# A change to a kernel

A Trainium2 kernel in raw Bass. Each change is traced through the code before it is run; then its result is given, and at the end why.

## The inputs

From the reference program:

~~~python
kernel_name = 'mk_xattn_ffn_d2_seqx_r4_46dfd6'
~~~

The reference program's inputs, by name, type and shape:

~~~text
x: float32 [2, 1024, 256]
ctx_768: float32 [2, 77, 192]
L0_xattn_Wq: float32 [256, 1024]
L0_xattn_Wk: float32 [192, 1024]
L0_xattn_Wv: float32 [192, 1024]
L0_xattn_Wo: float32 [1024, 256]
L0_xattn_bo: float32 [256]
L0_xattn_q_down: float32 [256, 32]
L0_xattn_q_up: float32 [32, 1024]
L0_xattn_q_alpha: float32 [1]
L0_xattn_k_down: float32 [192, 32]
L0_xattn_k_up: float32 [32, 1024]
L0_xattn_k_alpha: float32 [1]
L0_xattn_v_down: float32 [192, 32]
L0_xattn_v_up: float32 [32, 1024]
L0_xattn_v_alpha: float32 [1]
L0_xattn_o_down: float32 [1024, 32]
L0_xattn_o_up: float32 [32, 256]
L0_xattn_o_alpha: float32 [1]
L0_xattn_Wk_ipa: float32 [192, 1024]
L0_xattn_Wv_ipa: float32 [192, 1024]
L0_ffn_Wr1: float32 [256, 64]
L0_ffn_br1: float32 [64]
L0_ffn_Wr2: float32 [64, 8]
L0_ffn_br2: float32 [8]
L0_ffn_Ws1: float32 [256, 1024]
L0_ffn_bs1: float32 [1024]
L0_ffn_Ws2: float32 [1024, 256]
L0_ffn_bs2: float32 [256]
L0_ffn_We1: float32 [8, 256, 1024]
L0_ffn_be1: float32 [8, 1024]
L0_ffn_We2: float32 [8, 1024, 256]
L0_ffn_be2: float32 [8, 256]
L1_xattn_Wq: float32 [256, 256]
L1_xattn_bq: float32 [256]
L1_xattn_Wk: float32 [256, 192]
L1_xattn_bk: float32 [256]
L1_xattn_Wv: float32 [256, 192]
L1_xattn_bv: float32 [256]
L1_xattn_Wo: float32 [256, 256]
L1_xattn_bo: float32 [256]
L1_ffn_router_w: float32 [256, 8]
L1_ffn_w_in: float32 [8, 256, 256]
L1_ffn_b_in: float32 [8, 256]
L1_ffn_w_out: float32 [8, 256, 256]
L1_ffn_b_out: float32 [8, 256]
~~~

## The kernel

This version passes the check below. Parts that the changes do not touch are left out, as marked.

~~~python
import math
from contextlib import ExitStack
import concourse.bass as bass
from concourse import mybir
FP = mybir.dt.float32
FR = mybir.dt.float32r
I32 = mybir.dt.int32
ALU = mybir.AluOpType
ACT = mybir.ActivationFunctionType
AX = mybir.AxisListType
P = 128
NB, SEQ, D = 2, 1024, 256
TOK = NB * SEQ
NT = TOK // P
DK = D // P
KEYS, IPA, DC = 77, 4, 192
CP, CK = 96, 2
RANK = 32
E, TOPK = 8, 2
TOKEN, GATE, ROW = D, D + 1, D + 2
ST = 256
# ... lines 22 to 27 left out
LOW = 32
SPLIT = LOW + 1
class Layer:
    def __init__(self, n, heads, dh, segments, lora, hid, shared, func):
        self.n, self.heads, self.dh, self.segments = n, heads, dh, segments
        self.lora, self.hid, self.shared, self.func = lora, hid, shared, func
        self.scale = dh ** -0.5
        self.by_head = len(segments) == 1
        self.hp = P // dh
        self.groups = heads // self.hp
        self.n_g = self.hp * KEYS
        self.cols = heads * KEYS
        self.chunks = -(-self.cols // P)
# ... lines 41 to 43 left out
        self.c0 = [g * self.n_g // P for g in range(self.groups)]
# ... lines 45 to 47 left out
        self.tiles = ROUTED + self.sh_tiles
LAYERS = [
# ... lines 50 to 54 left out
class Stage:
    def __init__(self, sync, tensor, gpsimd, vector, scalar, evacuated):
        self.sync, self.tensor, self.gpsimd, self.vector, self.scalar = sync, tensor, gpsimd, vector, scalar
        self.evacuated = evacuated
# ... lines 59 to 84 left out
def wait(eng, sem, value):
    if not isinstance(value, int) or value > 0:
        eng.wait_ge(sem, value)
# ... lines 88 to 97 left out
        self.s_x, self.s_c, self.s_st = sem("prep_x_loaded"), sem("prep_const"), sem("prep_stats")
        self.s_zf = sem("prep_zero_tile")
    def load(self, sp):
        sp.dma_start(self.g.X[:], self.x.rearrange("(t p) d -> p t d", p=P)).then_inc(self.s_x, 16)
    def zero_slots(self, sp):
        rows = self.g.xs.rearrange("(a p) d -> p a d", p=P)
        sp.wait_ge(self.s_zf, 3)
        for a in range(0, rows.shape[1], 2):
            sp.dma_start(rows[:, a:a + 2, :], self.g.zero[:]).then_inc(self.g.s_zeroed, 16)
        for acc in self.g.acc[1:]:
            rows = acc[0:TOK].rearrange("(a p) d -> p a d", p=P)
            for a in range(0, NT, 2):
                sp.dma_start(rows[:, a:a + 2, :], self.g.zero[:, :, 0:D]).then_inc(self.g.s_zeroed, 16)
    def constants(self, pool):
        g, gp = self.g, self.nc.gpsimd
        gp.memset(g.ident[:], 0.0).then_inc(self.s_c, 1)
        gp.memset(g.before[:], 1.0).then_inc(self.s_c, 1)
        gp.memset(g.ones[:], 1.0).then_inc(self.s_c, 1)
        pool.wait_ge(self.s_c, 3)
        gp.affine_select(out=g.ident[:], in_=g.ident[:], compare_op=ALU.not_equal, fill=1.0,
                         base=0, pattern=[[-1, P]], channel_multiplier=1).then_inc(self.s_c, 1)
        gp.affine_select(out=g.before[:], in_=g.before[:], compare_op=ALU.is_gt, fill=0.0,
                         base=0, pattern=[[1, P]], channel_multiplier=-1).then_inc(self.s_c, 1)
        gp.iota(g.iota_e[:], pattern=[[0, NT], [1, E]], base=0, channel_multiplier=0,
                allow_small_or_imprecise_dtypes=True).then_inc(self.s_c, 1)
        gp.iota(g.iota_thr[:], pattern=[[0, E], [P, TOK // P]], base=0, channel_multiplier=0,
                allow_small_or_imprecise_dtypes=True).then_inc(self.s_c, 1)
        gp.iota(g.iota_tile[:], pattern=[[1, ROUTED], [0, E]], base=0, channel_multiplier=0,
                allow_small_or_imprecise_dtypes=True).then_inc(self.s_c, 1)
        gp.memset(g.zero[:, :, 0:D], 0.0).then_inc(self.s_zf, 1)
        gp.memset(g.zero[:, :, GATE:ROW], 0.0).then_inc(self.s_zf, 1)
        gp.iota(g.zero[:, :, TOKEN:GATE], pattern=[[0, 2], [1, 1]], base=TOK, channel_multiplier=1,
                allow_small_or_imprecise_dtypes=True).then_inc(self.s_zf, 1)
    def ones(self, dve):
        dve.wait_ge(self.s_c, 8)
        self.nc.vector.tensor_copy(self.g.ones_r[:], self.g.ones[:]).then_inc(self.s_st, 1)
    def tile_statistics(self, dve, t):
        if t == 0:
            dve.wait_ge(self.s_x, 16)
        self.nc.vector.bn_stats(self.g.stats[:, t, :], self.g.X[:, t, :]).then_inc(self.s_st, 1)
    def statistics(self, dve):
        g, v = self.g, self.nc.vector
        dve.wait_ge(self.s_st, 1 + NT)
        for t in range(NT):
            last = v.bn_aggr(g.mv[:, t, :], g.stats[:, t, :])
        last.then_inc(self.s_st, 1)
        dve.wait_ge(self.s_st, 2 + NT)
# ... lines 145 to 147 left out
        self.s_v, self.s_q, self.s_r = sem(tag + "_var_eps"), sem(tag + "_sqrt"), sem(tag + "_chain")
    def act(self, act):
        act.wait_ge(self.s_v, 1)
        self.nc.scalar.activation(self.g.sq[:], self.g.ve[:], ACT.Sqrt).then_inc(self.s_q, 1)
    def dve(self, dve):
        g, v, s_r = self.g, self.nc.vector, self.s_r
        v.tensor_scalar(g.ve[:], g.mv[:, :, 1], EPS, None, ALU.add).then_inc(self.s_v, 1)
        dve.wait_ge(self.s_q, 1)
        v.reciprocal(g.rstd[:], g.sq[:]).then_inc(s_r, 1)
        dve.wait_ge(s_r, 1)
        v.tensor_tensor(g.sq[:], g.rstd[:], g.rstd[:], ALU.mult).then_inc(s_r, 1)
        dve.wait_ge(s_r, 2)
        v.tensor_tensor(g.sq[:], g.sq[:], g.ve[:], ALU.mult).then_inc(s_r, 1)
        dve.wait_ge(s_r, 3)
        v.tensor_scalar(g.sq[:], g.sq[:], -0.5, 1.5, ALU.mult, ALU.add).then_inc(s_r, 1)
        dve.wait_ge(s_r, 4)
        v.tensor_tensor(g.rstd[:], g.rstd[:], g.sq[:], ALU.mult).then_inc(s_r, 1)
        dve.wait_ge(s_r, 5)
def first_setup(nc, ctx, own, g, L, w, sem, prepare):
    T = f"as{L.n}_"
    deviation = InverseDeviation(nc, g, sem, T + "ln")
    s_c, s_w = sem(T + "context_loaded"), [sem(f"{T}wk_wv_loaded{i}") for i in range(2)]
    s_q, s_lq = sem(T + "wq_wo_loaded"), sem(T + "low_rank_loaded")
    s_mask, s_zero, s_al = sem(T + "context_masked"), sem(T + "zeroed"), sem(T + "alpha")
    s_lk, s_low = sem(T + "ctx_lora"), sem(T + "ctx_lora_copied")
    s_ch, s_cl = sem(T + "context_high"), sem(T + "context_low")
    s_wh, s_wl = sem(T + "wk_wv_high"), sem(T + "wk_wv_low")
    s_kv, s_bh, s_bl = sem(T + "kv"), sem(T + "block_diagonal_high"), sem(T + "block_diagonal_low")
    s_u, s_us, s_uh, s_ul = sem(T + "low_rank"), sem(T + "wq_wo_sum"), sem(T + "wq_wo_high"), sem(T + "wq_wo_low")
    s_a, s_ahi, s_alo = sem(T + "a"), sem(T + "a_high"), sem(T + "a_low")
    s_b, s_bhi, s_blo = sem(T + "b"), sem(T + "b_high"), sem(T + "b_low")
    G, n, hp, dh = L.groups, L.n_g, L.hp, L.dh
    HD = L.heads * dh
    NC = 2 * CK
    JB = NB * KEYS
    org = KEYS - IPA
    with ExitStack() as staged:
        raw = [staged.enter_context(nc.sbuf_tensor(T + name, [P, NC, HD], FP)) for name in ("wk", "wv")]
        rh, rl = (staged.enter_context(nc.sbuf_tensor(T + name, [P, 1, 2, NC, P], FR)) for name in ("wh0", "wl0"))
    g.Bh[L.n], g.Bl[L.n] = (own.enter_context(nc.sbuf_tensor(f"{name}{L.n}", [P, NB, L.chunks, D], FR)) for name in ("B_high", "B_low"))
    sb = lambda name, shape, dt=FP: ctx.enter_context(nc.sbuf_tensor(T + name, shape, dt))
    pb = lambda name, shape: ctx.enter_context(nc.psum_tensor(T + name, shape, FP))
    wh, wl = (rh, sb("wh1", [P, 1, 2, NC, P], FR)), (rl, sb("wl1", [P, 1, 2, NC, P], FR))
    c, ci = sb("ctx", [CP, CK, NB, KEYS]), sb("ctx_ipa", [CP, CK, NB, KEYS])
    ch, cl = sb("ctx_high", [P, 1 + NC, JB], FR), sb("ctx_low", [P, 1 + NC, JB], FR)
    low = sb("low", [P, 2, JB])
    wq, wo, bo = sb("wq", [P, G, D]), sb("wo", [P, G, D]), sb("bo", [1, D])
    qh, ql = sb("qh", [P, 2, D], FR), sb("ql", [P, 2, D], FR)
    oh, ol = sb("oh", [P, G, D], FR), sb("ol", [P, G, D], FR)
    kd, vd = sb("kd", [CP, CK, RANK]), sb("vd", [CP, CK, RANK])
    qu, qd, od, ou = sb("qu", [RANK, HD]), sb("qd", [RANK, D]), sb("od", [RANK, HD]), sb("ou", [RANK, D])
    al, head0 = sb("al", [RANK, 4]), sb("head0", [1, P])
    kh, kl = sb("kh", [P, 2, NB, n], FR), sb("kl", [P, 2, NB, n], FR)
    vh, vl = sb("vh", [P, NB, sum(L.win)], FR), sb("vl", [P, NB, sum(L.win)], FR)
    ps_kv = pb("ps_kv", [P, 2, 2, 256])
    ps_u = pb("ps_u", [P, 2, 512])
    ps_a = pb("ps_a", [P, 2, 512])
    ps_b = pb("ps_b", [P, 2, 2, D])
    Ah, Al, Bh, Bl = g.Ah[L.n], g.Al[L.n], g.Bh[L.n], g.Bl[L.n]
    base = [sum(L.win[:gi]) for gi in range(G)]
    off = [base[gi] + gi * n - P * L.c0[gi] for gi in range(G)]
    b_items = [(b, c0, min(2, L.chunks - c0)) for b in range(NB) for c0 in range(0, L.chunks, 2)]
# ... lines 210 to 213 left out
    keys = lambda gi: slice(gi * n, (gi + 1) * n)
    def diagonal(gi, ks, vs):
        for hh in range(hp):
# ... lines 217 to 219 left out
    def sync(sp):
        for dst, src in small:
            sp.dma_start(dst[:], src).then_inc(s_c, 16)
        for i, s in enumerate(s_w):
            half = slice(i * HD // 2, (i + 1) * HD // 2)
            for dst, src in zip(raw, (w["wk"], w["wv"])):
                sp.dma_start(dst[:, :, half], src[:, :, half]).then_inc(s, 16)
            if i == 0:
                for dst, src in ranks:
                    sp.dma_start(dst[:], src).then_inc(s_lq, 16)
                for dst, src in outer:
                    sp.dma_start(dst[:], src).then_inc(s_q, 16)
        prepare.load(sp)
        prepare.zero_slots(sp)
    def tensor(pe):
        def keys_values(gi):
            pe.wait_ge(s_wl, 2 * (gi + 1))
            wait(pe, s_bl, gi - 1)
            for i in range(2):
                for k in range(NC):
                    j = k + 1 if k else i
                    last = product(nc, ps_kv[:, gi % 2, i, 0:JB], (wh[gi % 2][:, 0, i, k, :], wl[gi % 2][:, 0, i, k, :]),
                                   (ch[:, j, :], cl[:, j, :]), k == 0, k == NC - 1)
            last.then_inc(s_kv, 1)
        pe.wait_ge(s_c, 16 * len(small))
        pe.wait_ge(s_mask, 3)
        for i, down in enumerate((kd, vd)):
# ... lines 247 to 252 left out
        for gi in range(G):
# ... lines 254 to 268 left out
        for i, (b, c0, nch) in enumerate(b_items):
            wait(pe, s_blo, i - 1)
            for k in range(c0, c0 + nch):
# ... lines 272 to 275 left out
                for gi in over:
                    v0 = base[gi] + (k - L.c0[gi]) * P
# ... lines 278 to 280 left out
    def gpsimd(pool):
        gp = nc.gpsimd
        for zeros in (kh, kl, vh, vl):
            gp.memset(zeros[:].bitcast(FP), 0.0).then_inc(s_zero, 1)
        prepare.constants(pool)
        first = L.segments[0][1]
        gp.memset(head0[:, 0:first], 1.0).then_inc(s_zero, 1)
        gp.memset(head0[:, first:], 0.0).then_inc(s_zero, 1)
        for gi in range(G):
# ... lines 290 to 293 left out
    def vector(dve):
        v = nc.vector
        for zeros in (ch, cl):
# ... lines 297 to 309 left out
        for j, src in ((0, c[:, 0]), (1, c[:, 0]), (2, c[:, 1])):
# ... lines 311 to 322 left out
        tiles = 0
        for gi in range(G):
# ... lines 325 to 343 left out
        for i, (b, k, nch) in enumerate(b_items):
            dve.wait_ge(s_bhi, i + 1)
            v.tensor_tensor(Bl[:, b, k:k + nch, :], ps_b[:, i % 2, 0:nch, :], Bh[:, b, k:k + nch, :], ALU.subtract).then_inc(s_blo, 1)
    def scalar(act):
        a = nc.scalar
        def high_w(gi):
            if gi % (G // 2) == 0:
                act.wait_ge(s_w[gi // (G // 2)], 32)
            wait(act, s_kv, gi - 1)
            for i in range(2):
                a.copy(wh[gi % 2][:, 0, i], raw[i][:, :, cols(gi)]).then_inc(s_wh, 1)
        def high_diagonal(gi):
            act.wait_ge(s_kv, gi + 1)
            wait(act, s_a, DK * (gi - 1))
            if gi == 0:
                act.wait_ge(s_zero, 6)
# ... lines 360 to 362 left out
        act.wait_ge(s_mask, 3)
        for j, src in ((0, c[:, 0]), (1, c[:, 0]), (2, c[:, 1])):
            a.copy(ch[0:CP, j], src.rearrange("p b j -> p (b j)"))
        a.copy(ch[0:CP, 3:], ci[:].rearrange("p k b j -> p k (b j)")).then_inc(s_ch, 1)
        act.wait_ge(s_al, 1)
        for i in range(2):
            act.wait_ge(s_lk, i + 1)
            a.activation(low[CP:P, i], ps_u[0:RANK, i, 0:JB], ACT.Copy, scale=al[:, 1 + i:2 + i]).then_inc(s_low, 1)
            act.wait_ge(s_low, i + 1)
            a.copy(ch[CP:P, i], low[CP:P, i]).then_inc(s_ch, 1)
# ... lines 373 to 375 left out
        for gi in range(G):
            for r, (src, dst) in enumerate(((wq, qh[:, gi % 2]), (wo, oh[:, gi]))):
                act.wait_ge(s_us, 2 * gi + r + 1)
                if r == 0:
                    wait(act, s_a, DK * (gi - 1))
                a.copy(dst, src[:, gi, :]).then_inc(s_uh, 1)
            if gi + 2 < G:
                high_w(gi + 2)
            if gi + 1 < G:
                high_diagonal(gi + 1)
            for k in range(DK):
                act.wait_ge(s_a, DK * gi + k + 1)
                a.copy(Ah[:, :, k, keys(gi)], ps_a[:, k, 0:NB * n].rearrange("p (b j) -> p b j", b=NB)).then_inc(s_ahi, 1)
        deviation.act(act)
        for i, (b, k, nch) in enumerate(b_items):
# ... lines 391 to 645 stand in the diff
    s_s, s_mx, s_sub, s_exp = sem(T + "scores"), sem(T + "max"), sem(T + "shifted"), sem(T + "exp")
    s_sum, s_inv, s_pn = sem(T + "sum"), sem(T + "inverse"), sem(T + "probs")
    s_pt, s_phi, s_plo = sem(T + "probs_transposed"), sem(T + "probs_high"), sem(T + "probs_low")
    s_o, s_res, s_bn, s_pad, s_aggr = sem(T + "out"), sem(T + "residual"), sem(T + "bn"), sem(T + "pad"), sem(T + "aggr")
    H, NS, CH = L.heads, len(L.segments), L.chunks
    sb = lambda name, shape, dt=FP: ctx.enter_context(nc.sbuf_tensor(T + name, shape, dt))
    pb = lambda name, shape: ctx.enter_context(nc.psum_tensor(T + name, shape, FP))
    xn = sb("xn", [P, 2, D])
    xh, xl = sb("xh", [P, 2, DK, P], FR), sb("xl", [P, 2, DK, P], FR)
    sm = sb("sm", [P, L.cols])
    pr = sb("pr", [P, 2, L.pad])
    mx, su, inv = sb("mx", [P, H, NS]), sb("su", [P, H, NS]), sb("inv", [P, H, NS])
    ph, pl = sb("ph", [P, CH, P], FR), sb("pl", [P, CH, P], FR)
    ps_x = pb("ps_x", [P, 512])
    NS2 = 2 if L.by_head else 1
    ps_s = pb("ps_s", [P, NS2, 512 * (-(-L.cols // 512))])
    ps_p = pb("ps_p", [P, 512 * (-(-L.pad // 512))])
    ps_o = pb("ps_o", [P, 512])
    NK, HB = L.banks, H // L.banks
    banked = [ps_s[:, i].rearrange("p (b x) -> p b x", b=NK)[:, :, 0:L.cols // NK] for i in range(NS2)]
    scores_of = [a.rearrange("p b (h j) -> p b h j", j=KEYS) for a in banked]
    shifted = sm[:, :].rearrange("p (b h j) -> p b h j", b=NK, j=KEYS)
    maxima = mx[:].rearrange("p (b h) s -> p b h s", b=NK)
    probs_t = ps_p[:, 0:L.pad].rearrange("p (c t) -> p c t", t=P)
    Ah, Al, Bh, Bl = g.Ah[L.n], g.Al[L.n], g.Bh[L.n], g.Bl[L.n]
    parts = (slice(0, 4), slice(4, CH))
# ... lines 672 to 841 left out
def allocate(nc, ctx, sem):
    sb = lambda name, shape, dt=FP: ctx.enter_context(nc.sbuf_tensor(name, shape, dt))
    g = Shared()
    g.X = sb("X", [P, NT, D])
    g.stats, g.mv = sb("stats", [P, NT, 6]), sb("mean_var", [P, NT, 2])
    g.ve, g.sq, g.rstd = sb("var_eps", [P, NT]), sb("deviation", [P, NT]), sb("rstd", [P, NT])
    g.ident, g.before, g.ones = sb("ident", [P, P]), sb("before", [P, P]), sb("ones", [P, P])
# ... lines 849 to 851 left out
    g.zero = sb("zero", [P, 2, ROW])
    g.iota_tile = sb("iota_tile", [P, ROUTED, E])
    g.xs = nc.dram_tensor("slots_in", [SLOTS, ROW], FP, kind="Internal").ap()
    g.acc = [nc.dram_tensor(f"accumulated{a}", [TOK + P, D], FP, kind="Internal").ap() for a in range(ST // P)]
    g.Ah, g.Al, g.Bh, g.Bl = {}, {}, {}, {}
    return g
def attention_operands(nc, ctx, g, L):
    sb = lambda name, shape: ctx.enter_context(nc.sbuf_tensor(f"{name}{L.n}", shape, FR))
    g.Ah[L.n], g.Al[L.n] = sb("A_high", [P, NB, DK, L.cols]), sb("A_low", [P, NB, DK, L.cols])
    if not L.lora:
        g.Bh[L.n], g.Bl[L.n] = sb("B_high", [P, NB, L.chunks, D]), sb("B_low", [P, NB, L.chunks, D])
        g.row = sb("row", [P, NB, L.cols])
class Chain:
    def __init__(self, nc, sem, T):
        self.nc, self.sem, self.done = nc, sem(T + "chain"), 0
# ... lines 867 to 871 left out
        v, src, to, d = self.nc.vector, bufs[0], 1, 1
# ... lines 873 to 896 left out
class Dense:
    CT = 4
    def __init__(self, nc, ctx, g, L, w, sem):
        self.nc, self.g, self.L, self.w, self.sem = nc, g, L, w, sem
        T = self.T = "d_"
        sb = lambda name, shape, dt=FP: ctx.enter_context(nc.sbuf_tensor(T + name, shape, dt))
        self.NC, self.NE, self.W = NT // self.CT, E, DK * L.hid
        C = self.CT * P
# ... lines 905 to 914 left out
    def load(self, sp, e):
        q = e % 2
        wait(sp, self.s_w1l, e - 1)
        sp.dma_start(self.w1s[:, q, :], self.w["w1"][e]).then_inc(self.s_w1d[q], 16)
        wait(sp, self.s_w2l, e - 1)
        sp.dma_start(self.w2s[:, q, :], self.w["w2"][e]).then_inc(self.s_w2d[q], 16)
        wait(sp, self.s_h, self.L.m1 * self.NC * (e - 1))
        sp.dma_start(self.b1s[:, q, :], self.w["b1"][e]).then_inc(self.s_b1d[q], 16)
# ... lines 923 to 936 left out
    def prepare(self):
        nc, g, sem, T, CT, NC = self.nc, self.g, self.sem, self.T, self.CT, self.NC
        C = CT * P
        xh, xl, ex = self.xh, self.xl, self.ex
        deviation = InverseDeviation(nc, g, sem, T + "ln")
        s_w, s_rh, s_rl = sem(T + "router_loaded"), sem(T + "router_high"), sem(T + "router_low")
        s_xn, s_t = sem(T + "xn"), sem(T + "transposed")
        s_xh, s_xl = sem(T + "x_high"), sem(T + "x_low")
        s_r, s_rc, s_lg, s_mx, s_sh = (sem(T + n) for n in ("logits_t", "logits_t_copied", "logits", "max", "shifted"))
# ... lines 946 to 1034 left out
        nc, g, L, sem, T, CT, NC = self.nc, self.g, self.L, self.sem, self.T, self.CT, self.NC
# ... lines 1036 to 1197 left out
class Route:
# ... lines 1199 to 1226 left out
    CT, RH = 4, D // 4
    def staging(self, nc):
        T, CT, RH = self.T, self.CT, self.RH
# ... lines 1230 to 1236 left out
    def sync(self, sp):
        w = self.w
        for dst, src in ((self.r1[:], w["r1"]), (self.rb1[:], w["rb1"]), (self.r2[:], w["r2"]),
                         (self.rb2[:, 0, :], w["rb2"].to_broadcast([P, E]))):
            sp.dma_start(dst, src).then_inc(self.s_w, 16)
# ... lines 1242 to 1402 left out
def experts(nc, ctx, g, m, L, w, sem, router, idle, early):
# ... lines 1404 to 1439 left out
    S = L.sh_tiles
    ROWS = ST // P
# ... lines 1442 to 1503 left out
    def sync(sp):
        def load_w1(e, u, q):
            sp.dma_start(w1s[:, q, :], w["w1"][e].rearrange("a p n -> p (a n)")).then_inc(s_w1d[q], 16)
        def load_w2(e, u, q):
            sp.dma_start(w2s[:, q, :], w["w2"][e].rearrange("a p n -> p (a n)")).then_inc(s_w2d[q], 16)
        def step(j, q):
            static = isinstance(j, int)
            if not static or j < J:
                e = expert(sp, j, False)
                wait(sp, s_w1l, unit(j) - 1)
                load_w1(e, unit(j), 1 - q)
                wait(sp, s_xlo, j - 1)
                if static and j == S:
                    for half in m.s_sc:
                        sp.wait_ge(half, 16 * TOPK * NT // 2)
                if rows_of(j) == 1:
                    r0 = PAIRS * ST + (j - FIRST) * P
                    sp.dma_start(xin[:, q, 0, :], g.xs[r0:r0 + P, :]).then_inc(s_xl[q], 16)
                else:
                    rows = g.xs.rearrange("(j a p) d -> j p a d", p=P, a=ROWS)
                    rows = rows[j - S] if static else rows[bass.ds(j - S, 1)].rearrange("j p a d -> p (j a) d")
                    sp.dma_start(xin[:, q], rows).then_inc(s_xl[q], 16)
            if not static or S < j <= J:
                e = expert(sp, j - 1, False)
                wait(sp, s_w2l, unit(j - 1) - 1)
                load_w2(e, unit(j - 1), q)
        router.sync(sp)
        load_w1(slice(E, E + 1), 0, 0)
        load_w2(slice(E, E + 1), 0, 0)
        sp.dma_start(b1s[:], w["b1"].rearrange("e p m -> p e m")).then_inc(s_b1, 16)
        sp.dma_start(b2s[:], w["b2"].rearrange("(a e) d -> a e d", a=1).to_broadcast([P, NE, D])).then_inc(s_b2, 16)
        sp.wait_ge(router.s_eid, 1)
        step(S, S % 2)
        early.load(sp)
        steps(sp, step, S + 1, J + 1, (S + 3, FIRST - 1))
    def tensor(pe):
        def make(shared):
            def step(j, q):
                static = isinstance(j, int)
                if not static or j + 1 < J:
# ... lines 1544 to 1551 left out
                    for k in range(DK):
                        for a in range(rows_of(j + 1)):
                            ks = slice(k * P, (k + 1) * P)
                            src = m.xn[:, ROWS * (j + 1) + a, ks] if direct else xin[:, 1 - q, a, ks]
                            last = nc.tensor.transpose(ps_x[:, 1 - q, k, a * P:(a + 1) * P], src, g.ident[:])
                    last.then_inc(s_tr, 1)
                if not static or 0 <= j < J:
                    common = is_shared(j, shared)
                    wq = 0 if common else 1 - q
# ... lines 1561 to 1571 left out
                if not static or j >= 1:
                    common = is_shared(j - 1, shared)
                    wq = 0 if common else q
# ... lines 1575 to 1577 left out
                    for a in range(rows_of(j - 1)):
                        o = ps_o[:, 1 - q, a, :]
                        for i in range(M1):
                            ts = slice(a * P, (a + 1) * P)
# ... lines 1582 to 1593 left out
    def scalar(act):
        def make(shared):
            def step(j, q):
# ... lines 1597 to 1603 left out
                if not static or 0 <= j < J:
# ... lines 1605 to 1608 left out
                    for mp in range(MP):
                        wait(act, s_m1, j * MP + mp + 1)
                        wait(act, s_hl, (j - 1) * MP + mp + 1)
                        for i in range(MG):
                            c = MG * mp + i
                            last = nc.scalar.activation(hf[:, c, 0:n], ps_h[:, (q * MP + mp) % 4, i, 0:n], L.func,
                                                        bias=b1s[:, e, c:c + 1])
# ... lines 1616 to 1620 left out
                if shared and not static or static and 0 <= j - 2 < S:
                    wait(act, s_sx, j - 1)
                    rows = g.acc[0][0:TOK].rearrange("(j a p) d -> j p a d", p=P, a=ROWS)
# ... lines 1624 to 1629 left out
                elif not static or j - 2 >= S:
                    wait(act, s_ev, j - 1)
                    n = j - 2 - S
                    for a in range(rows_of(j - 2)):
                        last = nc.scalar.activation(yo[:, q, a, :], yo[:, q, a, :], ACT.Copy,
                                                    scale=gate[:, n, a:a + 1] if static else gate[:, bass.ds(n, 1), a:a + 1])
# ... lines 1636 to 1653 left out
    def vector(dve):
        def make(shared):
            def step(j, q):
                static = isinstance(j, int)
                if not static or j + 1 < J:
                    if not is_shared(j + 1, shared):
# ... lines 1660 to 1662 left out
                        rows = slice(0, rows_of(j + 1))
# ... lines 1664 to 1667 left out
                if not static or 0 <= j < J:
                    w = P * rows_of(j)
                    for mp in range(MP):
                        wait(dve, s_hh, j * MP + mp + 1)
                        ms = slice(MG * mp, MG * (mp + 1))
                        nc.vector.tensor_tensor(hl[:, q, ms, 0:w], hf[:, ms, 0:w], hh[:, q, ms, 0:w], ALU.subtract).then_inc(s_hl, 1)
                if not static or 1 <= j <= J:
# ... lines 1675 to 1682 left out
                    rows = rows_of(j - 1)
                    nc.vector.tensor_tensor(yo[:, 1 - q, 0:rows], ps_o[:, 1 - q, 0:rows], b2s[:, e, :].to_broadcast([P, rows, D]),
                                            ALU.add).then_inc(s_ev, 1)
                    if is_shared(j - 1, shared):
# ... lines 1687 to 1689 left out
                        nc.vector.tensor_tensor(x, x, yo[:, 1 - q], ALU.add).then_inc(s_sx, 1)
# ... lines 1691 to 1700 left out
        def between(eng, c):
            if c == 1:
                low_w1(eng, 0, 0)
            if c == 2:
                high_w2(eng, 0, 0)
                low_x(eng, 0, 0)
            if c == 3:
                low_w2(eng, 0, 0)
# ... lines 1709 to 1712 left out
    return Stage(sync, tensor, gpsimd, vector, scalar, (s_ev, J))
class Reload:
    PARTS = 4
    def __init__(self, nc, ctx, g, m, L, sem):
        self.nc, self.g, self.m = nc, g, m
        T = f"l{L.n}_"
        self.s_x = [sem(f"{T}x_loaded{i}") for i in range(self.PARTS)]
        self.s_bn, self.s_sum = sem(T + "bn"), sem(T + "summed")
        self.other = ctx.enter_context(nc.sbuf_tensor(T + "other", [P, NT, D], FP))
    def sync(self, sp):
        for n in (ROUTED - 2, ROUTED - 1):
            sp.wait_ge(self.m.s_st[n % 2], self.m.stored(n))
        each = NT // self.PARTS
        for i, s in enumerate(self.s_x):
# ... lines 1727 to 1740 stand in the diff
            last = self.nc.vector.bn_aggr(self.g.mv[:, t, :], self.g.stats[:, t, :])
        last.then_inc(self.s_bn, 1)
        dve.wait_ge(self.s_bn, NT + 1)
class Early:
    def __init__(self, space, w):
        HD = LAYERS[1].heads * LAYERS[1].dh
        G = LAYERS[1].groups
        shapes = {"ctx": [CP, CK, NB, KEYS], "wk": [CP, CK, HD], "wv": [CP, CK, HD], "wq": [P, G, D], "wo": [P, G, D],
                  "bo": [1, D], "bq": [P, G], "bk": [P, G], "bv": [P, G]}
        self.w, self.tiles, at = w, {}, 0
        for name, shape in shapes.items():
            n = math.prod(shape[1:])
            flat = space[0:shape[0], at:at + n]
            dims = [f"d{i}" for i in range(len(shape) - 1)]
            sizes = {d: size for d, size in zip(dims[1:], shape[2:])}
            self.tiles[name] = flat.rearrange(f"p ({' '.join(dims)}) -> p {' '.join(dims)}", **sizes)
            at += n
    def semaphores(self, sem):
        self.s_w, self.s_wk, self.s_wv, self.s_wq = (sem("early_" + n) for n in ("ctx", "wk", "wv", "wq_wo"))
    def load(self, sp):
        for names, loaded in ((("ctx",), self.s_w), (("wk", "bk"), self.s_wk), (("wv", "bv"), self.s_wv),
                              (("wq", "wo", "bo", "bq"), self.s_wq)):
            for name in names:
                sp.dma_start(self.tiles[name][:], self.w[name]).then_inc(loaded, 16)
def build(nc, t, out):
    with ExitStack() as ctx:
        handles = []
        def sem(name):
            handles.append(nc.alloc_semaphore(name=name))
            return handles[-1]
        g = allocate(nc, ctx, sem)
        part = lambda p: {k[len(p):]: a for k, a in t.items() if k.startswith(p)}
        weights = lambda L: {**part(f"a{L.n}_"), "ctx": t["ctx"]}
        def attend(own, L, prepare, before, early, after):
            with ExitStack() as setup:
# ... lines 1776 to 1782 stand in the diff
            attention_operands(nc, own, g, L0)
            run(nc, *attend(own, L0, Prepare(nc, g, t["x"], sem), None, None, None))
        m = Shared()
        sb = lambda name, shape, dt=FP: ctx.enter_context(nc.sbuf_tensor(f"m{L0.n}_{name}", shape, dt))
        m.slots, m.eid = sb("slots", [P, TOPK, NT], I32), sb("tile_expert", [1, L0.tiles + 1], I32)
        m.token, m.gate = sb("token", [P, ROUTED, ST // P], I32), sb("gate", [P, ROUTED, ST // P])
        m.space = sb("xn", [P, NT * ROW])
        m.yo = sb("yo", [P, 2, ST // P, D])
        m.xn = m.space[:].rearrange("p (t d) -> p t d", t=NT)
        early = Early(m.space, weights(L1))
        idle = [h for h in handles if h is not g.s_zeroed]
        early.semaphores(sem)
        m.s_sc = [sem(f"m{L0.n}_scattered{q}") for q in range(2)]
        with ExitStack() as mix:
            w = part(f"m{L0.n}_")
            router = Route(nc, mix, g, m, L0, w, sem)
            mixture = experts(nc, mix, g, m, L0, w, sem, router, idle, early)
        with ExitStack() as own:
            attention_operands(nc, own, g, L1)
            before = Reload(nc, own, g, m, L1, sem)
            run(nc, mixture, *attend(own, L1, None, before, early, mixture))
        for h in idle:
            nc.release_semaphore(h)
        with ExitStack() as last:
            dense = Dense(nc, last, g, L1, part(f"m{L1.n}_"), sem)
            dense.prepare()
            dense.run(out)
def host_layouts(inputs):
# ... lines 1811 to 1815 left out
    rows = lambda a, p: c(a.reshape(a.shape[0] // p, p, a.shape[1]).transpose(1, 0, 2))
# ... lines 1817 to 1834 left out
    def experts(p, w1, b1, w2, b2):
        n, _, hid = w1.shape
# ... lines 1837 to 1867 left out
~~~

## The check

Each version is built for the chip and then run in the instruction-level simulator with its race detector on. The run must end, and the outputs must be finite and agree with the reference within bounds. A version can fail by a data race, a semaphore race, a deadlock, NaN or inf, wrong values, a read of memory that it has not written, or a refusal by the build. The simulator fills memory that was never written with NaN and refuses most reads of bytes that still belong to an earlier tile. The race detector takes semaphore waits and drains, with what follows from them, as order. Queue order serves between TensorE's matmuls and transposes, except in the row-tile case below; on another engine it does not order a compute instruction's write after an earlier compute instruction's read, whatever the distance. It also counts as data races, when nothing orders them, two engines on one PSUM bank and 32-partition quadrant, reads included; two matmuls from different row tiles of one tiling mode into one bank and quadrant; and two Pool instructions in which different Q7 cores both read or both write the same 16 partitions, the cores being counted from each operand's start partition. A wait on an engine's compute instruction covers its earlier compute instructions. Most reads of SBUF or PSUM bytes last written under another tensor's name are refused, padding included.

## Change 1, to the kernel above

~~~diff
--- before.py
+++ after.py
@@ -391,255 +391,130 @@
             act.wait_ge(s_b, i + 1)
             a.copy(Bh[:, b, k:k + nch, :], ps_b[:, i % 2, 0:nch, :]).then_inc(s_bhi, 1)
     return Stage(sync, tensor, gpsimd, vector, scalar, (s_blo, len(b_items)))
-def attention_setup(nc, ctx, g, L, w, sem, prepare, before, early, after):
+def second_setup(nc, ctx, g, L, sem, before, early, after):
     T = f"as{L.n}_"
-    s_lq = sem(T + "low_rank_loaded")
     deviation = InverseDeviation(nc, g, sem, T + "ln")
-    s_mask = sem(T + "context_masked")
-    s_zero, s_row, s_al = sem(T + "zeroed"), sem(T + "row_zeroed"), sem(T + "alpha")
-    s_lk, s_lk_sb = sem(T + "ctx_lora"), sem(T + "ctx_lora_copied")
-    s_kv, s_bd = sem(T + "kv"), sem(T + "block_diagonal")
-    s_u, s_u_sb = sem(T + "low_rank"), sem(T + "low_rank_copied")
+    s_zk, s_zv, s_zh, s_row = sem(T + "k_zeroed"), sem(T + "v_zeroed"), sem(T + "head_mask"), sem(T + "row_zeroed")
+    s_kv, s_bk, s_bv = sem(T + "kv"), sem(T + "k_block_diagonal"), sem(T + "v_block_diagonal")
+    s_u, s_uh, s_ul = sem(T + "k_bias_row"), sem(T + "k_bias_row_high"), sem(T + "k_bias_row_low")
     s_a, s_ahi, s_alo = sem(T + "a"), sem(T + "a_high"), sem(T + "a_low")
     s_b, s_bhi, s_blo = sem(T + "b"), sem(T + "b_high"), sem(T + "b_low")
-    s_r = sem(T + "rows")
     G, n, hp, dh = L.groups, L.n_g, L.hp, L.dh
     HD = L.heads * dh
-    org = KEYS - IPA
-    KA = min(DK, 512 // n)
+    JB = NB * KEYS
     sb = lambda name, shape, dt=FP: ctx.enter_context(nc.sbuf_tensor(T + name, shape, dt))
     pb = lambda name, shape: ctx.enter_context(nc.psum_tensor(T + name, shape, FP))
-    if early:
-        c, wk, wv, wq, wo, bo, bq, bk, bv = (early.tiles[n] for n in ("ctx", "wk", "wv", "wq", "wo", "bo", "bq", "bk", "bv"))
-        s_w, s_wk, s_wv, s_wq = early.s_w, early.s_wk, early.s_wv, early.s_wq
-        n_w, n_wk, n_wv, n_wq = 1, 2, 2, 4
-    else:
-        c = sb("ctx", [CP, CK, NB, KEYS])
-        wk, wv = sb("wk", [CP, CK, HD]), sb("wv", [CP, CK, HD])
-        wq, wo = sb("wq", [P, G, D]), sb("wo", [P, G, D])
-        bo = sb("bo", [1, D])
-        s_w, s_wk, s_wv, s_wq = (sem(T + n) for n in ("context_loaded", "wk_loaded", "wv_loaded", "wq_wo_loaded"))
-        ci = sb("ctx_ipa", [CP, CK, NB, KEYS])
-        wki, wvi = sb("wki", [CP, CK, HD]), sb("wvi", [CP, CK, HD])
-        kd, vd = sb("kd", [CP, CK, RANK]), sb("vd", [CP, CK, RANK])
-        ku, vu = sb("ku", [RANK, HD]), sb("vu", [RANK, HD])
-        qu, qd = sb("qu", [RANK, HD]), sb("qd", [RANK, D])
-        od, ou = sb("od", [RANK, HD]), sb("ou", [RANK, D])
-        al = sb("al", [RANK, 4])
-        loads = [(kd, w["kd"]), (vd, w["vd"]), (al, w["alphas"].to_broadcast([RANK, 4])), (c, w["ctx"]), (ci, w["ctx"])]
-        loads_k = [(wk, w["wk"]), (ku, w["ku"]), (wki, w["wki"])]
-        loads_v = [(wv, w["wv"]), (vu, w["vu"]), (wvi, w["wvi"])]
-        loads_q = [(wq, w["wq"]), (wo, w["wo"]), (bo, w["bo"])]
-        loads_lq = [(qu, w["qu"]), (qd, w["qd"]), (od, w["od"]), (ou, w["ou"])]
-        low = sb("low", [RANK, 2, NB, KEYS])
-        n_w, n_wk, n_wv, n_wq = len(loads), len(loads_k), len(loads_v), len(loads_q)
+    c, wk, wv, wq, wo, bo, bq, bk, bv = (early.tiles[n] for n in ("ctx", "wk", "wv", "wq", "wo", "bo", "bq", "bk", "bv"))
     head0 = sb("head0", [1, P])
     kbd = sb("kbd", [P, G, NB, n])
     vbd = sb("vbd", [P, NB, sum(L.win)])
-    ps_kv = pb("ps_kv", [P, 2, 2, 256])
+    ps_kv = pb("ps_kv", [P, 2, G, 512])
     ps_u = pb("ps_u", [P, 2, 512])
     ps_a = pb("ps_a", [P, 2, 512])
-    ps_b = pb("ps_b", [P, 2, 2, D])
-    half_a = lambda i: ps_a[:, i % 2, 0:KA * n].rearrange("p (k j) -> p k j", k=KA)
+    ps_b = ps_kv[:, 0].rearrange("p q (a d) -> p q a d", d=D)
     base = [sum(L.win[:gi]) for gi in range(G)]
     off = [base[gi] + gi * n - P * L.c0[gi] for gi in range(G)]
-    a_items = [(b, k) for b in range(NB) for k in range(0, DK, KA)]
-    b_items = [(b, ch, min(2, L.chunks - ch)) for b in range(NB) for ch in range(0, L.chunks, 2)]
-    def first_head(eng):
-        keys = L.segments[0][1]
-        eng.memset(head0[:, 0:keys], 1.0).then_inc(s_zero, 1)
-        eng.memset(head0[:, keys:], 0.0).then_inc(s_zero, 1)
-    def sync(sp):
-        groups = () if early else ((loads, s_w), (loads_k, s_wk), (loads_v, s_wv), (loads_lq, s_lq), (loads_q, s_wq))
-        for group, loaded in groups:
-            for dst, src in group:
-                sp.dma_start(dst[:], src).then_inc(loaded, 16)
-        if prepare:
-            prepare.load(sp)
-        if prepare:
-            prepare.zero_slots(sp)
-        if before:
-            before.sync(sp)
-    n_u = 2
+    a_items = [(gi, b, k) for gi in range(G) for b in range(NB) for k in range(DK)]
+    b_items = [(b, c0, min(2, L.chunks - c0)) for b in range(NB) for c0 in range(0, L.chunks, 2)]
+    keys = lambda gi: slice(gi * n, (gi + 1) * n)
+    kv = lambda rows, gi, i: ps_kv[rows, i, gi, 0:JB].rearrange("p (b j) -> p b j", b=NB)
+    first = L.segments[0][1]
     def tensor(pe):
         stage_over(pe, after)
-        pe.wait_ge(s_w, 16 * n_w)
-        if L.lora:
-            pe.wait_ge(s_mask, 2)
-            for i, down in enumerate((kd, vd)):
+        pe.wait_ge(early.s_w, 16)
+        for gi in range(G):
+            for i, (weights, loaded) in enumerate(((wk, early.s_wk), (wv, early.s_wv))):
+                if gi == 0:
+                    pe.wait_ge(loaded, 32)
                 for k in range(CK):
-                    last = nc.tensor.matmul(ps_u[0:RANK, i, 0:NB * KEYS], down[:, k, :], c[:, k], start=k == 0, stop=k == CK - 1)
-                last.then_inc(s_lk, 1)
-        def keys_values(gi):
-            wait(pe, s_bd, gi - 1)
-            for i, (main, ipa, up) in enumerate(((wk, wki, ku), (wv, wvi, vu)) if L.lora else ((wk, 0, 0), (wv, 0, 0))):
-                gs = slice(gi * P, gi * P + P)
-                if gi == 0:
-                    pe.wait_ge((s_wk, s_wv)[i], 16 * (n_wk, n_wv)[i])
-                parts = [(main[:, k, gs], c[:, k]) for k in range(CK)]
-                if L.lora:
-                    parts += [(ipa[:, k, gs], ci[:, k]) for k in range(CK)]
-                    parts.append((up[:, gs], low[:, i]))
-                for lhs, rhs in parts:
-                    if rhs is parts[-1][1] and L.lora and gi == 0 and i == 0:
-                        pe.wait_ge(s_lk_sb, 2)
-                    last = nc.tensor.matmul(ps_kv[:, gi % 2, i, 0:NB * KEYS], lhs, rhs, start=rhs is parts[0][1],
-                                            stop=rhs is parts[-1][1])
+                    last = nc.tensor.matmul(ps_kv[:, i, gi, 0:JB], weights[:, k, gi * P:(gi + 1) * P], c[:, k],
+                                            start=k == 0, stop=k == CK - 1)
             last.then_inc(s_kv, 1)
-        keys_values(0)
-        keys_values(1)
-        if L.lora:
-            pe.wait_ge(s_al, 2)
-        for gi in range(G):
-            gs = slice(gi * P, gi * P + P)
-            if L.lora:
-                for r, (up, down) in enumerate(((qu, qd), (od, ou))):
-                    wait(pe, s_u_sb, gi * n_u + r - 1)
-                    nc.tensor.matmul(ps_u[:, r, 0:D], up[:, gs], down[:], start=True, stop=True).then_inc(s_u, 1)
-            if gi + 2 < G:
-                keys_values(gi + 2)
-            if gi == 0:
-                pe.wait_ge(s_wq, 16 * n_wq)
-            pe.wait_ge(s_bd, gi + 1)
-            if not L.lora:
-                for b in range(NB):
-                    wait(pe, s_u_sb, gi * n_u + b - 1)
-                    nc.tensor.matmul(ps_u[0:1, b, 0:n], bq[:, gi:gi + 1], kbd[:, gi, b, :], start=True,
-                                     stop=True).then_inc(s_u, 1)
-            else:
-                pe.wait_ge(s_u_sb, gi * n_u + 2)
-            for j, (b, k0) in enumerate(a_items):
-                a = gi * len(a_items) + j
-                wait(pe, s_alo, a - 1)
-                for k in range(k0, k0 + KA):
-                    last = nc.tensor.matmul(half_a(a)[:, k - k0, :], wq[:, gi, k * P:(k + 1) * P], kbd[:, gi, b, :],
-                                            start=True, stop=True)
-                last.then_inc(s_a, 1)
-        for i, (b, ch0, nch) in enumerate(b_items):
+        pe.wait_ge(early.s_wq, 64)
+        for a, (gi, b, k) in enumerate(a_items):
+            if (b, k) == (0, 0):
+                pe.wait_ge(s_bk, gi + 1)
+                for r in range(NB):
+                    wait(pe, s_ul, gi * NB + r - 1)
+                    nc.tensor.matmul(ps_u[0:1, r, 0:n], bq[:, gi:gi + 1], kbd[:, gi, r, :], start=True, stop=True).then_inc(s_u, 1)
+            wait(pe, s_alo, a - 1)
+            nc.tensor.matmul(ps_a[:, a % 2, 0:n], wq[:, gi, k * P:(k + 1) * P], kbd[:, gi, b, :], start=True, stop=True).then_inc(s_a, 1)
+        pe.wait_ge(s_bv, G)
+        pe.wait_ge(s_zh, 2)
+        for i, (b, c0, nch) in enumerate(b_items):
             wait(pe, s_blo, i - 1)
-            for ch in range(ch0, ch0 + nch):
+            for ch in range(c0, c0 + nch):
                 over = [gi for gi in range(G) if gi * n < (ch + 1) * P and (gi + 1) * n > ch * P]
                 for gi in over:
                     v0 = base[gi] + (ch - L.c0[gi]) * P
-                    last = nc.tensor.matmul(ps_b[:, i % 2, ch - ch0, :], vbd[:, b, v0:v0 + P], wo[:, gi, :],
+                    last = nc.tensor.matmul(ps_b[:, i % 2, ch - c0, :], vbd[:, b, v0:v0 + P], wo[:, gi, :],
                                             start=gi == over[0], stop=ch > 0 and gi == over[-1])
                 if ch == 0:
                     last = nc.tensor.matmul(ps_b[:, i % 2, 0, :], head0[:], bo[:], start=False, stop=True)
             last.then_inc(s_b, 1)
     def gpsimd(pool):
         stage_over(pool, after)
-        if prepare:
-            prepare.constants(pool)
-        if L.lora:
-            nc.gpsimd.memset(kbd[:], 0.0).then_inc(s_zero, 1)
-            first_head(nc.gpsimd)
-        if early:
-            nc.gpsimd.memset(g.row[:].bitcast(FP), 0.0).then_inc(s_row, 1)
+        gp = nc.gpsimd
+        gp.memset(g.row[:].bitcast(FP), 0.0).then_inc(s_row, 1)
+        gp.memset(head0[:, 0:first], 1.0).then_inc(s_zh, 1)
+        gp.memset(head0[:, first:], 0.0).then_inc(s_zh, 1)
+        for i in range(before.PARTS):
+            before.add(pool, i)
     def vector(dve):
         stage_over(dve, after)
-        if not L.lora:
-            first_head(nc.vector)
-            for zeros in (kbd, vbd):
-                nc.vector.memset(zeros[:], 0.0).then_inc(s_zero, 1)
-        if L.lora:
-            dve.wait_ge(s_w, 16 * n_w)
-            nc.vector.memset(c[:, :, :, org:], 0.0).then_inc(s_mask, 1)
-            nc.vector.memset(ci[:, :, :, 0:org], 0.0).then_inc(s_mask, 1)
-            nc.vector.tensor_scalar(al[:], al[:], 1.0 / RANK, None, ALU.mult).then_inc(s_al, 1)
-            nc.vector.memset(vbd[:], 0.0).then_inc(s_zero, 1)
-            prepare.ones(dve)
-            dve.wait_ge(s_al, 1)
-            dve.wait_ge(s_lq, 16 * len(loads_lq))
-            nc.vector.tensor_scalar(qd[:], qd[:], al[:, 0:1], None, ALU.mult)
-            nc.vector.tensor_scalar(ou[:], ou[:], al[:, 3:4], None, ALU.mult).then_inc(s_al, 1)
-        dve.wait_ge(s_zero, 4)
-        def block_diagonal(gi):
+        v = nc.vector
+        v.memset(vbd[:], 0.0).then_inc(s_zv, 1)
+        dve.wait_ge(s_zv, 1)
+        dve.wait_ge(early.s_wv, 32)
+        for gi in range(G):
             dve.wait_ge(s_kv, gi + 1)
             for hh in range(hp):
-                rows = slice(dh * hh, dh * (hh + 1))
-                for i in range(2):
-                    src = ps_kv[rows, gi % 2, i, 0:NB * KEYS].rearrange("p (b j) -> p b j", b=NB)
-                    at = hh * KEYS + (off[gi] if i else 0)
-                    dst = vbd[rows, :, at:at + KEYS] if i else kbd[rows, gi, :, at:at + KEYS]
-                    if L.lora:
-                        last = nc.vector.tensor_copy(dst, src)
-                    else:
-                        last = nc.vector.tensor_scalar(dst, src, (bv if i else bk)[rows, gi:gi + 1], None, ALU.add)
-            last.then_inc(s_bd, 1)
-        added = [0]
-        def add_tile():
-            if added[0] < NT:
-                if before:
-                    before.add(dve, added[0])
-                else:
-                    prepare.tile_statistics(dve, added[0])
-                added[0] += 1
-        if not L.lora:
-            dve.wait_ge(s_wk, 16 * n_wk)
-            dve.wait_ge(s_wv, 16 * n_wv)
-        block_diagonal(0)
-        block_diagonal(1)
-        dve.wait_ge(s_wq, 16 * n_wq)
-        for gi in range(G):
-            if L.lora:
-                for r, dst in enumerate((wq, wo)):
-                    dve.wait_ge(s_u, gi * n_u + r + 1)
-                    nc.vector.tensor_tensor(dst[:, gi, :], dst[:, gi, :], ps_u[:, r, 0:D], ALU.add).then_inc(s_u_sb, 1)
-            if gi + 2 < G:
-                block_diagonal(gi + 2)
-            if not L.lora:
-                for b in range(NB):
-                    u = gi * n_u + b
-                    if u == 0:
-                        dve.wait_ge(s_row, 1)
-                    dve.wait_ge(s_u, u + 1)
-                    nc.vector.tensor_copy(g.row[0:1, b, gi * n:(gi + 1) * n], ps_u[0:1, u % 2, 0:n]).then_inc(s_r, 1)
-                    dve.wait_ge(s_r, 1 + u)
-                    nc.vector.tensor_tensor(g.row[LOW:SPLIT, b, gi * n:(gi + 1) * n], ps_u[0:1, u % 2, 0:n],
-                                            g.row[0:1, b, gi * n:(gi + 1) * n], ALU.subtract).then_inc(s_u_sb, 1)
-            for j, (b, k0) in enumerate(a_items):
-                a = gi * len(a_items) + j
-                dve.wait_ge(s_ahi, a + 1)
-                at = (slice(None), b, slice(k0, k0 + KA), slice(gi * n, (gi + 1) * n))
-                nc.vector.tensor_tensor(g.Al[L.n][at], half_a(a), g.Ah[L.n][at], ALU.subtract).then_inc(s_alo, 1)
-                for _ in range(KA):
-                    if gi > 0:
-                        add_tile()
-            if prepare and gi == G - 2:
-                prepare.statistics(dve)
-                deviation.dve(dve)
-        for i, (b, ch, nch) in enumerate(b_items):
+                rows, at = slice(dh * hh, dh * (hh + 1)), hh * KEYS + off[gi]
+                last = v.tensor_scalar(vbd[rows, :, at:at + KEYS], kv(rows, gi, 1), bv[rows, gi:gi + 1], None, ALU.add)
+            last.then_inc(s_bv, 1)
+        for a, (gi, b, k) in enumerate(a_items):
+            if (b, k) == (0, 0):
+                for r in range(NB):
+                    dve.wait_ge(s_uh, gi * NB + r + 1)
+                    v.tensor_tensor(g.row[LOW:SPLIT, r, keys(gi)], ps_u[0:1, r, 0:n], g.row[0:1, r, keys(gi)], ALU.subtract).then_inc(s_ul, 1)
+            dve.wait_ge(s_ahi, a + 1)
+            v.tensor_tensor(g.Al[L.n][:, b, k, keys(gi)], ps_a[:, a % 2, 0:n], g.Ah[L.n][:, b, k, keys(gi)], ALU.subtract).then_inc(s_alo, 1)
+        tiles = 0
+        for i, (b, c0, nch) in enumerate(b_items):
+            for _ in range(2):
+                before.tile_statistics(dve, tiles)
+                tiles += 1
             dve.wait_ge(s_bhi, i + 1)
-            nc.vector.tensor_tensor(g.Bl[L.n][:, b, ch:ch + nch, :], ps_b[:, i % 2, 0:nch, :],
-                                    g.Bh[L.n][:, b, ch:ch + nch, :], ALU.subtract).then_inc(s_blo, 1)
-            for _ in range(nch):
-                add_tile()
-        while added[0] < NT:
-            add_tile()
-        if before:
-            before.statistics(dve)
-            deviation.dve(dve)
+            v.tensor_tensor(g.Bl[L.n][:, b, c0:c0 + nch, :], ps_b[:, i % 2, 0:nch, :], g.Bh[L.n][:, b, c0:c0 + nch, :], ALU.subtract).then_inc(s_blo, 1)
+        for t in range(tiles, NT):
+            before.tile_statistics(dve, t)
+        before.statistics(dve)
+        deviation.dve(dve)
     def scalar(act):
         stage_over(act, after)
-        if L.lora:
-            act.wait_ge(s_al, 1)
-            for i in range(2):
-                act.wait_ge(s_lk, i + 1)
-                nc.scalar.activation(low[:, i], ps_u[0:RANK, i, 0:NB * KEYS].rearrange("p (b j) -> p b j", b=NB),
-                                     ACT.Copy, scale=al[:, 1 + i:2 + i]).then_inc(s_lk_sb, 1)
+        a_ = nc.scalar
+        a_.copy(kbd[:].rearrange("p g b j -> p (g b j)"), g.zero[:, 0, 0:1].to_broadcast([P, G * NB * n])).then_inc(s_zk, 1)
+        act.wait_ge(s_zk, 1)
+        act.wait_ge(early.s_wk, 32)
         for gi in range(G):
-            for j, (b, k0) in enumerate(a_items):
-                a = gi * len(a_items) + j
-                act.wait_ge(s_a, a + 1)
-                nc.scalar.copy(g.Ah[L.n][:, b, k0:k0 + KA, gi * n:(gi + 1) * n], half_a(a)).then_inc(s_ahi, 1)
-            if prepare and gi == G - 2:
-                deviation.act(act)
-        for i, (b, ch, nch) in enumerate(b_items):
+            act.wait_ge(s_kv, gi + 1)
+            for hh in range(hp):
+                rows, at = slice(dh * hh, dh * (hh + 1)), hh * KEYS
+                last = a_.activation(kbd[rows, gi, :, at:at + KEYS], kv(rows, gi, 0), ACT.Identity, bias=bk[rows, gi:gi + 1])
+            last.then_inc(s_bk, 1)
+        act.wait_ge(s_row, 1)
+        for a, (gi, b, k) in enumerate(a_items):
+            if (b, k) == (0, 0):
+                for r in range(NB):
+                    act.wait_ge(s_u, gi * NB + r + 1)
+                    a_.copy(g.row[0:1, r, keys(gi)], ps_u[0:1, r, 0:n]).then_inc(s_uh, 1)
+            act.wait_ge(s_a, a + 1)
+            a_.copy(g.Ah[L.n][:, b, k, keys(gi)], ps_a[:, a % 2, 0:n]).then_inc(s_ahi, 1)
+        for i, (b, c0, nch) in enumerate(b_items):
             act.wait_ge(s_b, i + 1)
-            nc.scalar.copy(g.Bh[L.n][:, b, ch:ch + nch, :], ps_b[:, i % 2, 0:nch, :]).then_inc(s_bhi, 1)
-        if before:
-            deviation.act(act)
-    return Stage(sync, tensor, gpsimd, vector, scalar, (s_blo, len(b_items)))
+            a_.copy(g.Bh[L.n][:, b, c0:c0 + nch, :], ps_b[:, i % 2, 0:nch, :]).then_inc(s_bhi, 1)
+        deviation.act(act)
+    return Stage(before.sync, tensor, gpsimd, vector, scalar, (s_blo, len(b_items)))
 def attention(nc, ctx, g, L, sem, after):
     T = f"at{L.n}_"
     s_xn, s_xt, s_xhi, s_xlo = sem(T + "xn"), sem(T + "x_transposed"), sem(T + "x_high"), sem(T + "x_low")
@@ -1727,14 +1602,15 @@
             ts = slice(i * each, (i + 1) * each)
             for acc, to in zip(self.g.acc, (self.g.X, self.other)):
                 sp.dma_start(to[:, ts, :], acc[0:TOK].rearrange("(t p) d -> p t d", p=P)[:, ts, :]).then_inc(s, 16)
-    def add(self, dve, t):
+    def add(self, pool, i):
         each = NT // self.PARTS
-        if t % each == 0:
-            dve.wait_ge(self.s_x[t // each], 32)
-        x = self.g.X[:, t, :]
-        self.nc.vector.tensor_tensor(x, x, self.other[:, t, :], ALU.add).then_inc(self.s_sum, 1)
-        dve.wait_ge(self.s_sum, t + 1)
-        self.nc.vector.bn_stats(self.g.stats[:, t, :], x).then_inc(self.s_bn, 1)
+        ts = slice(i * each, (i + 1) * each)
+        pool.wait_ge(self.s_x[i], 32)
+        x = self.g.X[:, ts, :]
+        self.nc.gpsimd.tensor_tensor(x, x, self.other[:, ts, :], ALU.add).then_inc(self.s_sum, 1)
+    def tile_statistics(self, dve, t):
+        dve.wait_ge(self.s_sum, t // (NT // self.PARTS) + 1)
+        self.nc.vector.bn_stats(self.g.stats[:, t, :], self.g.X[:, t, :]).then_inc(self.s_bn, 1)
     def statistics(self, dve):
         dve.wait_ge(self.s_bn, NT)
         for t in range(NT):
@@ -1776,7 +1652,7 @@
                 if L.lora:
                     first = first_setup(nc, setup, own, g, L, weights(L), sem, prepare)
                 else:
-                    first = attention_setup(nc, setup, g, L, weights(L), sem, prepare, before, early, after)
+                    first = second_setup(nc, setup, g, L, sem, before, early, after)
             return first, attention(nc, own, g, L, sem, first)
         L0, L1 = LAYERS
         with ExitStack() as own:
~~~

### Trace

1. The hunks in order.
 - `attention_setup` becomes `second_setup` for the second layer only. The LoRA branches and private weight tiles go, and the weights are always `early.tiles`.
 - Semaphores are renamed: 18 names go and 16 come.
 - PSUM: `ps_kv` becomes [P, 2, G, 512] and `ps_b` is a view of `ps_kv[:, 0]`.
 - `kbd` is zeroed and filled by ScalarE, `vbd` by VectorE, and `head0` by Pool.
 - The bias row's high half moves to ScalarE. A items are now one k each.
 - `Reload.add` becomes four Pool adds of four token tiles, with a new `tile_statistics` on VectorE.
 - The call in `attend` follows.

2. PSUM space and G. The layer table is left out. The early space holds NT*ROW = 4128 words. It needs 308 + 256 + 1024*G + 3*G words, so G = 4 would need 4672 and is excluded. G = 1 is excluded by the old unconditional `keys_values(1)`, whose weight slice needs a second group, and G = 3 would give HD = 384. With G = 2, `ps_kv` takes 2*2 banks, `ps_u` 2 and `ps_a` 2, which is 8. The old four tensors were 2+2+2+2 = 8 banks, so the same room is used. SBUF tiles are `head0`, `kbd` and `vbd` at their old shapes, so nothing grows. Could G be 3, giving 10 banks? The passing `first_setup` says nothing about this layer, but head counts that fit D = 256 give 2.

3. K and V products. PE waits `early.s_w` 16 (one DMA), `s_wk` 32 (`wk`, `bk`), and `s_wv` 32 (`wv`, `bv`), matching `Early.load`. gi=0 writes banks (0,0) and (1,0), then `s_kv` = 1; gi=1 writes banks (0,1) and (1,1), then `s_kv` = 2. ScalarE reads `kv(rows, gi, 0)`, and VectorE reads `kv(rows, gi, 1)`. These are always different banks, and PE is by then on the other gi. No bank is rewritten inside this loop, so no wait is missing.

4. Zeroing `kbd`. The source is `g.zero[:, 0, 0:1]`, inside columns 0:D that Pool's `gp.memset(g.zero[:, :, 0:D], 0.0)` wrote. Has ScalarE an order after it? In the first setup Pool runs `prepare.constants(pool)` and then the two `head0` memsets that carry `s_zero` to 6, and ScalarE executes `act.wait_ge(s_zero, 6)`. A wait on a Pool instruction covers earlier ones, so this closes. `g.zero` lives in the outer context and keeps its name. The copy reads a step-0 SBUF source and writes G*NB*n contiguous words, which is legal. `act.wait_ge(s_zk, 1)` orders the fills after it.

5. Filling `kbd` and `vbd`. `ACT.Identity` with `bias=bk[rows, gi:gi+1]` reads PSUM and an SBUF [dh, 1] operand at the same rows; `act.wait_ge(early.s_wk, 32)` covers `bk`. For V, `dve.wait_ge(s_zv, 1)` and `dve.wait_ge(early.s_wv, 32)` precede the adds. The last instruction per group increments `s_bk` or `s_bv`, covering earlier ones. The values are x + bias, as before, and `at` keeps `off[gi]` only for V.

6. Reused memory from the mixture. ScalarE now writes bytes that the mixture may have used. The body of `stage_over` is left out; the stage passes `(s_ev, J)`. The last evacuation follows all expert matmuls, whose operands were made from the staged weights, so earlier reads of them by ScalarE are behind that count. The trailing scale and add use `yo`, `m.token` and `gate`, which are allocated outside `mix`. The same reasoning covers Pool's `head0`.

7. Bias rows. PE for gi=0 writes `ps_u` banks 0 and 1 with no wait, giving `s_u` 1 and 2. ScalarE waits `s_row` 1 and then `s_u` 1, copies to `g.row[0:1, ...]`, and gives `s_uh` 1. VectorE waits `s_uh` 1, reads the same bank and the high half, writes partition 32, and gives `s_ul` 1. For gi=1, r=0 PE waits `s_ul` 1 (bank 0 free); for r=1 it waits 2. The readers are serial, so no bank conflict. Does VectorE write row 32 after Pool's memset? Its `s_uh` comes after ScalarE's `s_row` wait, so yes. One input is PSUM and one SBUF, which VectorE permits.

8. A items. There are 8: a=0 and a=1 need no `s_alo`; a=2 waits 1, so item 0 has been subtracted, and that in turn followed ScalarE's `s_ahi` 1. At a=4 PE waits `s_bk` 2, `s_ul` 1 and 2, then `s_alo` 3; a=7 waits 6. Could the three engines cross? Each orders bias rows before the item of (gi, 0, 0), and VectorE's V fills need only `s_kv`. No cycle appears.

9. `ps_b` over `ps_kv[:, 0]`. Item i writes bank (0, i%2), where K products stood. ScalarE's last read of bank (0,1) is before `s_bk` 2, which PE waited at a=4. VectorE never reads index 0 of that axis before the B items. VectorE's V reads are covered by `pe.wait_ge(s_bv, G)` anyway. The tensor name is unchanged, so reads of `ps_b` are not under a foreign name. Each item waits `s_blo` i-1. Within a bank the column groups follow each other: slot 0, with its `head0` addition, finishes before slot 1's start clears the bits. The Trainium skill's PSUM page says a start clears bits and not data, so slot 0 keeps its sum. `head0` is covered by `s_zh` 2 and `bo` by `s_wq` 64.

10. Pool adds. For i = 0..3, Pool waits `s_x[i]` 32, which is both DMAs of that part in full, and adds tiles 4i..4i+3 in place, SBUF only, all from partition 0. VectorE waits `s_sum` t//4 + 1: t=0 needs 1, t=5 needs 2, t=15 needs 4. Pool increments once per part, so the counts agree. SP's loads wait only on mixture stores, already issued by stages ahead of this one, so VectorE's waits inside the B loop end.

11. Tile count. Two statistics per B item: cols is 308 or 616, giving 3 or 5 chunks, so 4 or 6 items and 8 or 12 tiles; the tail loop does the rest up to 16. `s_bn` reaches 16, then 17 after aggregation, as `statistics` expects. `deviation.act` follows all ScalarE B copies and `deviation.dve` follows all statistics, which is consistent.

12. Hand-over to attention. `(s_blo, len(b_items))` implies the last reads of `kbd`, `vbd`, `head0` and all setup PSUM. Pool adds after that point touch `X` and `other`, which outlive the setup. Would attention read `X` too early? VectorE passes `s_sum` 4 before `rstd` exists, so normalised values come after it; the attention body is left out.

13. The trace finds no unclosed fault. The riskiest access is PE's B product into the bank of the K products, closed by `pe.wait_ge(s_bk, gi + 1)` at gi = 1; next is ScalarE's read of `g.zero`, closed by `s_zero` 6. The forecast is that the check passes, with residual doubt in omitted attention lines and the inferred G.

Verdict before the run: it passes the check (chance of passing: 86 in 100).

### Result

The version passed the check. It also gave the right result on a Trainium2 chip.

## Why change 1 passed

A near version failed with a data race:

~~~text
PsumBankConflict: PSUM bank conflict (core 0): DVE READ(as1_ps_kv) and the earlier Activation READ(as1_ps_kv) both use PSUM bank 0, partitions 0-31, and nothing orders them: the earlier instruction is Activation instruction #650 and engine DVE is only synchronized with Activation instructions through #646.
Prior Instruction I-8765 : ACT Activation wait:S[as1_kv]>=1 out=[dt.float32@as1_kbd_set:[[1232, 32], [308, 2], [1, 77]]] in=[dt.float32@as1_ps_kv_set:[[1024, 32], [1, 154]], dt.float32@m0_xn_set+2614:[[4128, 32], [1, 1]], 1, 0] func=ActivationFunctionType.Identity 
[cut]
~~~

From that version to this one:

~~~diff
--- before.py
+++ after.py
@@ -409,8 +409,8 @@
     kbd = sb("kbd", [P, G, NB, n])
     vbd = sb("vbd", [P, NB, sum(L.win)])
-    ps_kv = pb("ps_kv", [P, 2, 2, 256])
+    ps_kv = pb("ps_kv", [P, 2, G, 512])
     ps_u = pb("ps_u", [P, 2, 512])
     ps_a = pb("ps_a", [P, 2, 512])
-    ps_b = pb("ps_b", [P, 2, 2, D])
+    ps_b = ps_kv[:, 0].rearrange("p q (a d) -> p q a d", d=D)
     base = [sum(L.win[:gi]) for gi in range(G)]
     off = [base[gi] + gi * n - P * L.c0[gi] for gi in range(G)]
@@ -418,5 +418,5 @@
     b_items = [(b, c0, min(2, L.chunks - c0)) for b in range(NB) for c0 in range(0, L.chunks, 2)]
     keys = lambda gi: slice(gi * n, (gi + 1) * n)
-    kv = lambda rows, gi, i: ps_kv[rows, gi % 2, i, 0:JB].rearrange("p (b j) -> p b j", b=NB)
+    kv = lambda rows, gi, i: ps_kv[rows, i, gi, 0:JB].rearrange("p (b j) -> p b j", b=NB)
     first = L.segments[0][1]
     def tensor(pe):
@@ -428,5 +428,5 @@
                     pe.wait_ge(loaded, 32)
                 for k in range(CK):
-                    last = nc.tensor.matmul(ps_kv[:, gi % 2, i, 0:JB], weights[:, k, gi * P:(gi + 1) * P], c[:, k],
+                    last = nc.tensor.matmul(ps_kv[:, i, gi, 0:JB], weights[:, k, gi * P:(gi + 1) * P], c[:, k],
                                             start=k == 0, stop=k == CK - 1)
             last.then_inc(s_kv, 1)
~~~

The easiest place to break is the pair of readers of `ps_kv`: ScalarE adds the bias to K for `kbd` while VectorE adds it to V for `vbd`. For each group both wait on PE's `s_kv`, and neither waits on the other engine, so nothing orders one after the other. They are safe because `ps_kv[:, i, gi, 0:JB]` in a [P, 2, G, 512] tensor gives each pair (i, gi) its own 2 KiB bank: K in the first two, V in the other two.

The near version used `ps_kv[:, gi % 2, i, 0:JB]` in [P, 2, 2, 256]. There K and V of one group are two 1 KiB halves of one bank. The message shows it: the Activation reads `as1_ps_kv` after `wait:S[as1_kv]>=1` with row step 1024, and a DVE read meets it in bank 0, partitions 0-31, unordered; the V `tensor_scalar` is the only VectorE read of `ps_kv` in that version. The rule is in the check and on the Trainium skill's PSUM page, where reads against reads collide too. In the old `attention_setup` VectorE made both reads, which protected the halves.

The four banks fit because `ps_b` became a view of `ps_kv[:, 0]`: 4 + 2 + 2 = 8. That reuse of the K banks is held by `pe.wait_ge(s_bk, gi + 1)`, reached for gi = 1 before item 4. Removing that wait was not run.

The trace in hindsight. The forecast was right. Step 3 decided it: ScalarE reads index 0 and VectorE index 1, always in different banks. Step 9 closed the reuse by `ps_b`.

Step 1 is false in "18 names go and 16 come": of the 18 unconditional Python names nine stay (`s_u` with a new semaphore string), nine go and seven are new. Its "A items are now one k each" is also false as a change: with n = 308, `min(DK, 512 // n)` was already 1.

Steps 2 and 11 rested on an inferred G and cols. The near message gives a `kbd` row of 1232 with a batch step of 308, so n is 308 and 1232 = 2 * 2 * 308, so G is 2, cols 616, chunks 5, with six B items and 12 tiles. Steps 6 and 12 rested on the left-out `stage_over` and attention body; the pass settles those doubts for this version.

To carry over. When work that one engine did on a PSUM tensor is split between two engines, recount which 2 KiB bank each engine's slice falls in, reads included, and look for a wait between every pair that shares a bank and quadrant.
